# Per-batch load semaphores with an ordered counter raised by the sync engine, in a three-block macaron kernel (FFN, Mamba, FFN)

A Trainium2 kernel in raw Bass, reviewed for correctness before it was run.

## The reference

~~~python
import numpy as np
import jax
import jax.numpy as jnp
def _softmax(x, axis=-1):
    return jax.nn.softmax(x, axis=axis)
def _gelu(x):
    return jax.nn.gelu(x, approximate=True)
def _silu(x):
    return jax.nn.silu(x)
def _sigmoid(x):
    return jax.nn.sigmoid(x)
def _layernorm(x, axis=-1, eps=1e-05):
    m = jnp.mean(x, axis=axis, keepdims=True)
    v = jnp.var(x, axis=axis, keepdims=True)
    return (x - m) / jnp.sqrt(v + eps)
def _scatter_add(tgt, idx, src, axis=0):
    return tgt.at[idx].add(src)
def _segment_sum(src, seg, n):
    return jax.ops.segment_sum(src, seg, n)
kernel_name = 'mk_macaron_d1_jaxref_r4_9d2037'
def setup_inputs(seed: int=0):
    np.random.seed(seed)
    _w = jnp.asarray
    def _L0_attn_setup():
        import jax, jax.numpy as jnp
        import numpy as np
        B_, L_, D_, E_, N_, DR_, DC_ = (2, 512, 256, 512, 16, 64, 4)
        key = jax.random.key(seed)
        ks = jax.random.split(key, 12)
        s = lambda fan: 1.0 / np.sqrt(fan)
        inp = {}
        inp['resid'] = jax.random.normal(ks[0], (B_, L_, D_), jnp.float32)
        inp['norm_w'] = jnp.ones((D_,), jnp.float32)
        inp['skip_w'] = jax.random.normal(ks[1], (E_, D_), jnp.float32) * s(D_)
        inp['in_w'] = jax.random.normal(ks[2], (E_, D_), jnp.float32) * s(D_)
        inp['conv_w'] = jax.random.normal(ks[3], (E_, DC_), jnp.float32) * s(DC_)
        inp['conv_b'] = jax.random.normal(ks[4], (E_,), jnp.float32) * 0.1
        inp['wd1'] = jax.random.normal(ks[5], (DR_, E_), jnp.float32) * s(E_)
        inp['wd2'] = jax.random.uniform(ks[6], (E_, DR_), jnp.float32, -1.0, 1.0) * DR_ ** (-0.5)
        dt = jnp.exp(jax.random.uniform(ks[7], (E_,), jnp.float32) * (np.log(0.1) - np.log(0.001)) + np.log(0.001))
        dt = jnp.clip(dt, 0.0001, None)
        inp['wd2_b'] = dt + jnp.log(-jnp.expm1(-dt))
        inp['wB'] = jax.random.normal(ks[8], (N_, E_), jnp.float32) * s(E_)
        inp['wC'] = jax.random.normal(ks[9], (N_, E_), jnp.float32) * s(E_)
        inp['A_log'] = jnp.log(jnp.broadcast_to(jnp.arange(1, N_ + 1, dtype=jnp.float32), (E_, N_)))
        inp['W_D'] = jnp.ones((E_,), jnp.float32)
        inp['out_w'] = jax.random.normal(ks[10], (D_, E_), jnp.float32) * s(E_)
        return inp
    _L0_attn_in = _L0_attn_setup()
    def _L0_ffn_setup():
        import jax, jax.numpy as jnp
        import numpy as np
        B, S, DIM = (4, 1024, 256)
        BASE_COUPLING = 0.1
        NUM_CYCLES = 3
        def _gelu(x):
            return jax.nn.gelu(x, approximate=False)
        def _coupling_net(h, w1, b1, w2, b2, w3, b3, w4, b4):
            h = _gelu(h @ w1 + b1)
            h = _gelu(h @ w2 + b2)
            h = _gelu(h @ w3 + b3)
            return jax.nn.sigmoid(h @ w4 + b4)
        def _global_net(h, w1, b1, w2, b2, w3, b3):
            h = _gelu(h @ w1 + b1)
            h = _gelu(h @ w2 + b2)
            return jax.nn.sigmoid(h @ w3 + b3)
        def _twist(x):
            o_r, o_i, p_r, p_i = jnp.split(x, 4, axis=-1)
            return jnp.concatenate([p_r, -p_i, -o_r, o_i], axis=-1)
        key = jax.random.key(seed)
        ks = jax.random.split(key, 9)
        d = DIM
        def w(k, fan_in, fan_out):
            return jax.random.normal(k, (fan_in, fan_out), dtype=jnp.float32) / np.sqrt(fan_in).astype(np.float32)
        inp = {'x': jax.random.normal(ks[0], (B, S, d), dtype=jnp.float32)}
        cn_dims = [(d, d), (d, d // 2), (d // 2, d // 4), (d // 4, 1)]
        for i, (a, b) in enumerate(cn_dims):
            inp[f'cn_w{i + 1}'] = w(ks[1 + i], a, b)
            inp[f'cn_b{i + 1}'] = jnp.zeros((b,), dtype=jnp.float32)
        gc_dims = [(d, d // 2), (d // 2, d // 4), (d // 4, 1)]
        for i, (a, b) in enumerate(gc_dims):
            inp[f'gc_w{i + 1}'] = w(ks[5 + i], a, b)
            inp[f'gc_b{i + 1}'] = jnp.zeros((b,), dtype=jnp.float32)
        inp['adaptive_range'] = jnp.full((1,), 0.2, dtype=jnp.float32)
        return inp
    _L0_ffn_in = _L0_ffn_setup()
    _d = {'L0_attn_resid': _L0_attn_in['resid'], 'L0_attn_norm_w': _L0_attn_in['norm_w'], 'L0_attn_skip_w': _L0_attn_in['skip_w'], 'L0_attn_in_w': _L0_attn_in['in_w'], 'L0_attn_conv_w': _L0_attn_in['conv_w'], 'L0_attn_conv_b': _L0_attn_in['conv_b'], 'L0_attn_wd1': _L0_attn_in['wd1'], 'L0_attn_wd2': _L0_attn_in['wd2'], 'L0_attn_wd2_b': _L0_attn_in['wd2_b'], 'L0_attn_wB': _L0_attn_in['wB'], 'L0_attn_wC': _L0_attn_in['wC'], 'L0_attn_A_log': _L0_attn_in['A_log'], 'L0_attn_W_D': _L0_attn_in['W_D'], 'L0_attn_out_w': _L0_attn_in['out_w'], 'L0_ffn_cn_w1': _L0_ffn_in['cn_w1'], 'L0_ffn_cn_b1': _L0_ffn_in['cn_b1'], 'L0_ffn_cn_w2': _L0_ffn_in['cn_w2'], 'L0_ffn_cn_b2': _L0_ffn_in['cn_b2'], 'L0_ffn_cn_w3': _L0_ffn_in['cn_w3'], 'L0_ffn_cn_b3': _L0_ffn_in['cn_b3'], 'L0_ffn_cn_w4': _L0_ffn_in['cn_w4'], 'L0_ffn_cn_b4': _L0_ffn_in['cn_b4'], 'L0_ffn_gc_w1': _L0_ffn_in['gc_w1'], 'L0_ffn_gc_b1': _L0_ffn_in['gc_b1'], 'L0_ffn_gc_w2': _L0_ffn_in['gc_w2'], 'L0_ffn_gc_b2': _L0_ffn_in['gc_b2'], 'L0_ffn_gc_w3': _L0_ffn_in['gc_w3'], 'L0_ffn_gc_b3': _L0_ffn_in['gc_b3'], 'L0_ffn_adaptive_range': _L0_ffn_in['adaptive_range']}
    _x0 = _d['L0_attn_resid']
    _d['L0_attn_resid'] = jax.random.normal(jax.random.fold_in(jax.random.key(seed), 1), (4, 1024, 256), dtype=_x0.dtype)
    del _x0
    return _d
def reference(L0_attn_resid, L0_attn_norm_w, L0_attn_skip_w, L0_attn_in_w, L0_attn_conv_w, L0_attn_conv_b, L0_attn_wd1, L0_attn_wd2, L0_attn_wd2_b, L0_attn_wB, L0_attn_wC, L0_attn_A_log, L0_attn_W_D, L0_attn_out_w, L0_ffn_cn_w1, L0_ffn_cn_b1, L0_ffn_cn_w2, L0_ffn_cn_b2, L0_ffn_cn_w3, L0_ffn_cn_b3, L0_ffn_cn_w4, L0_ffn_cn_b4, L0_ffn_gc_w1, L0_ffn_gc_b1, L0_ffn_gc_w2, L0_ffn_gc_b2, L0_ffn_gc_w3, L0_ffn_gc_b3, L0_ffn_adaptive_range):
    def _L0_attn_ref(resid, norm_w, skip_w, in_w, conv_w, conv_b, wd1, wd2, wd2_b, wB, wC, A_log, W_D, out_w):
        import jax, jax.numpy as jnp
        import numpy as np
        B_, L_, D_, E_, N_, DR_, DC_ = (2, 512, 256, 512, 16, 64, 4)
        eps = 1e-05
        xn = resid * jax.lax.rsqrt(jnp.mean(resid * resid, axis=-1, keepdims=True) + eps) * norm_w
        skip = jnp.einsum('bld,ed->ble', xn, skip_w)
        x = jnp.einsum('bld,ed->ble', xn, in_w)
        Dc = conv_w.shape[1]
        L = x.shape[1]
        xp = jnp.pad(x, ((0, 0), (Dc - 1, 0), (0, 0)))
        xc = conv_b + sum((xp[:, k:k + L, :] * conv_w[:, k] for k in range(Dc)))
        x = jax.nn.silu(xc)
        delta = jax.nn.softplus(jnp.einsum('blr,er->ble', jnp.einsum('ble,re->blr', x, wd1), wd2) + wd2_b)
        Bm = jnp.einsum('ble,ne->bln', x, wB)
        Cm = jnp.einsum('ble,ne->bln', x, wC)
        A = -jnp.exp(A_log)
        def step(h, inp):
            xt, dt, bt, ct = inp
            h = jnp.exp(dt[:, :, None] * A) * h + (dt * xt)[:, :, None] * bt[:, None, :]
            y = jnp.einsum('ben,bn->be', h, ct)
            return (h, y)
        h0 = jnp.zeros((x.shape[0], A.shape[0], A.shape[1]), x.dtype)
        xs = (jnp.swapaxes(x, 0, 1), jnp.swapaxes(delta, 0, 1), jnp.swapaxes(Bm, 0, 1), jnp.swapaxes(Cm, 0, 1))
        _, ys = jax.lax.scan(step, h0, xs)
        y = jnp.swapaxes(ys, 0, 1) + W_D * x
        y = y * jax.nn.silu(skip)
        out = jnp.einsum('ble,de->bld', y, out_w)
        return resid + out
    def _L0_ffn_ref(x, cn_w1, cn_b1, cn_w2, cn_b2, cn_w3, cn_b3, cn_w4, cn_b4, gc_w1, gc_b1, gc_w2, gc_b2, gc_w3, gc_b3, adaptive_range):
        import jax, jax.numpy as jnp
        import numpy as np
        B, S, DIM = (4, 1024, 256)
        BASE_COUPLING = 0.1
        NUM_CYCLES = 3
        def _gelu(x):
            return jax.nn.gelu(x, approximate=False)
        def _coupling_net(h, w1, b1, w2, b2, w3, b3, w4, b4):
            h = _gelu(h @ w1 + b1)
            h = _gelu(h @ w2 + b2)
            h = _gelu(h @ w3 + b3)
            return jax.nn.sigmoid(h @ w4 + b4)
        def _global_net(h, w1, b1, w2, b2, w3, b3):
            h = _gelu(h @ w1 + b1)
            h = _gelu(h @ w2 + b2)
            return jax.nn.sigmoid(h @ w3 + b3)
        def _twist(x):
            o_r, o_i, p_r, p_i = jnp.split(x, 4, axis=-1)
            return jnp.concatenate([p_r, -p_i, -o_r, o_i], axis=-1)
        global_context = x.mean(axis=1, keepdims=True)
        gf = _global_net(global_context, gc_w1, gc_b1, gc_w2, gc_b2, gc_w3, gc_b3)
        out = x
        for _ in range(NUM_CYCLES):
            tf = _coupling_net(out, cn_w1, cn_b1, cn_w2, cn_b2, cn_w3, cn_b3, cn_w4, cn_b4)
            combined = 0.7 * gf + 0.3 * tf
            coupling = BASE_COUPLING + adaptive_range * (combined - 0.5) * 2.0
            out = out + coupling * _twist(out)
        return out
    x = L0_attn_resid
    x = x + 0.5 * _L0_ffn_ref(_layernorm(x, axis=-1), L0_ffn_cn_w1, L0_ffn_cn_b1, L0_ffn_cn_w2, L0_ffn_cn_b2, L0_ffn_cn_w3, L0_ffn_cn_b3, L0_ffn_cn_w4, L0_ffn_cn_b4, L0_ffn_gc_w1, L0_ffn_gc_b1, L0_ffn_gc_w2, L0_ffn_gc_b2, L0_ffn_gc_w3, L0_ffn_gc_b3, L0_ffn_adaptive_range)
    x = x + _L0_attn_ref(_layernorm(x, axis=-1), L0_attn_norm_w, L0_attn_skip_w, L0_attn_in_w, L0_attn_conv_w, L0_attn_conv_b, L0_attn_wd1, L0_attn_wd2, L0_attn_wd2_b, L0_attn_wB, L0_attn_wC, L0_attn_A_log, L0_attn_W_D, L0_attn_out_w)
    x = x + 0.5 * _L0_ffn_ref(_layernorm(x, axis=-1), L0_ffn_cn_w1, L0_ffn_cn_b1, L0_ffn_cn_w2, L0_ffn_cn_b2, L0_ffn_cn_w3, L0_ffn_cn_b3, L0_ffn_cn_w4, L0_ffn_cn_b4, L0_ffn_gc_w1, L0_ffn_gc_b1, L0_ffn_gc_w2, L0_ffn_gc_b2, L0_ffn_gc_w3, L0_ffn_gc_b3, L0_ffn_adaptive_range)
    return x
_drawn_inputs = setup_inputs
def setup_inputs(seed=0):
    import zlib
    import numpy as np
    out = dict(_drawn_inputs(seed))
    spreads = {'L0_attn_norm_w': (1.0, 0.2),
     'L0_attn_W_D': (1.0, 0.2),
     'L0_ffn_cn_b1': (0.0, 0.8),
     'L0_ffn_cn_b2': (0.0, 0.8),
     'L0_ffn_cn_b3': (0.0, 0.8),
     'L0_ffn_gc_b1': (0.0, 0.8),
     'L0_ffn_gc_b2': (0.0, 0.8)}
    factors = {'L0_attn_conv_b': 3.39,
     'L0_attn_wd1': 8.0,
     'L0_attn_wd2': 8.0,
     'L0_attn_wd2_b': 5.92,
     'L0_attn_wB': 3.635,
     'L0_attn_wC': 3.919,
     'L0_attn_A_log': 6.748,
     'L0_ffn_cn_w1': 7.502,
     'L0_ffn_cn_w2': 7.868,
     'L0_ffn_cn_w3': 6.311,
     'L0_ffn_cn_w4': 7.012,
     'L0_ffn_gc_w1': 8.0,
     'L0_ffn_gc_w2': 8.0,
     'L0_ffn_gc_w3': 5.693}
    for name, (base, spread) in spreads.items():
        noise = np.random.default_rng([zlib.crc32(name.encode()), seed]).standard_normal(out[name].shape)
        drawn = base * np.exp(spread * noise) if base else spread * noise
        out[name] = jnp.asarray(drawn.astype(out[name].dtype))
    for name, factor in factors.items():
        out[name] = (out[name] * factor).astype(out[name].dtype)
    return out
~~~

## The kernel before

This version failed with a semaphore race:

~~~text
SemaphoreRace: DVE (I-5671) waits for semaphore $100 load_x >= 16, which can be met by SP (I-52) (incremented it to 16) and also by SP (I-55) (incremented it to 64): on hardware the wait may pass after either.
~~~

~~~python
from contextlib import ExitStack
import concourse.bass as bass
from concourse import mybir
F32 = mybir.dt.float32
BF16 = mybir.dt.bfloat16
ALU = mybir.AluOpType
ACT = mybir.ActivationFunctionType
AX = mybir.AxisListType
P = 128
BATCH, SEQ, DIM = 4, 1024, 256
INNER, STATE, RANK, TAPS = 512, 16, 64, 4
EPS = 1e-5
KD = DIM // P
KE = INNER // P
TILES = BATCH * SEQ // P
BT = SEQ // P
BANK = 512
HALVES = SEQ // BANK
XROWS = RANK + 2 * STATE
H3 = 64
CYCLES = 3
W256 = {"in": (0, INNER), "skip": (INNER, INNER), "w1": (2 * INNER, DIM), "w2": (2 * INNER + DIM, P),
        "g1": (2 * INNER + DIM + P, P)}
W256_COLS = 2 * INNER + DIM + 2 * P
W512 = {"xproj": (0, XROWS), "out": (XROWS, DIM), "conv": (XROWS + DIM, TAPS)}
_o = XROWS + DIM + TAPS
W512.update({"conv_b": (_o, 1), "D": (_o + 1, 1), "dt_b": (_o + 2, 1), "A_log": (_o + 3, STATE)})
W512_COLS = _o + 3 + STATE
W128 = {"w3": (0, H3), "g2": (H3, H3), "w4": (2 * H3, P)}
_o = 2 * H3 + P
for _n, _w in (("b2", 1), ("gb1", 1), ("norm", KD), ("b1", KD), ("b3", 1), ("b4", 1), ("gb3", 1), ("ar", 1)):
    W128[_n] = (_o, _w)
    _o += _w
W128_COLS = _o
W64 = {"dt": (0, INNER), "g3": (INNER, P), "gb2": (INNER + P, 1)}
W64_COLS = INNER + P + 1
class Chain:
    def __init__(self, engine, sem, per_turn=0, turn=0):
        self.engine, self.sem, self.count, self.per_turn, self.turn = engine, sem, 0, per_turn, turn
    def __call__(self, instruction):
        self.count += 1
        instruction.then_inc(self.sem, 1)
        self.engine.wait_ge(self.sem, self.turn * self.per_turn + self.count)
    def end(self):
        assert self.count == self.per_turn, self.count
def ffn(nc, sems, mem, name, load_sem, store):
    GROUP = 2
    TURNS = BATCH // GROUP
    GT = GROUP * BT
    STEPS = CYCLES * GROUP
    VEC_CHAIN = 1 + 1 + 3
    x_tok, w256, w128, w64 = mem["x_tok"], mem["w256"], mem["w128"], mem["w64"]
    ident, sign = mem["ident"], mem["sign"]
    with ExitStack() as ctx:
        sb = lambda n, s, d=F32: ctx.enter_context(nc.sbuf_tensor(f"{name}_{n}", s, d))
        sem = lambda n: ctx.enter_context(nc.semaphore(f"{name}_{n}"))
        bank = [ctx.enter_context(nc.psum_tensor(f"{name}_bank{i}", [P, BANK], F32)) for i in range(8)]
        stats = sb("stats", [P, GT, 6])
        scratch = sb("scratch", [P, 1])
        moments = sb("moments", [P, GT, 2])
        std = sb("std", [P, GT])
        rstd = sb("rstd", [P, GT])
        z_tok = sb("z_tok", [P, 4, DIM])
        state = sb("state", [P, KD, GROUP * SEQ])
        total = sb("total", [P, KD, GROUP])
        g1 = sb("g1", [P, GROUP])
        g2 = sb("g2", [H3, GROUP])
        gt = sb("gt", [P, GROUP])
        base = sb("base", [P, GROUP])
        slope = sb("slope", [P, 1])
        half_b4 = sb("half_b4", [P, 2])
        h1 = sb("h1", [P, KD, SEQ])
        h2 = sb("h2", [P, SEQ])
        h3 = sb("h3", [P, BANK])
        th = sb("th", [P, SEQ])
        couple = sb("couple", [P, SEQ])
        turned = sb("turned", [P, KD, SEQ])
        moments_ready, std_ready, z_ready = sem("moments"), sem("std"), sem("z")
        tr_ready, state_in, total_ready = sem("tr"), sem("state_in"), sem("total")
        pe_g, act_g, base_ready = sem("pe_g"), sem("act_g"), sem("base")
        l1_done, l2_done, l3_done, l4_done = sem("l1"), sem("l2"), sem("l3"), sem("l4")
        h1_ready, h2_ready, h3_ready, th_ready = sem("h1r"), sem("h2r"), sem("h3r"), sem("thr")
        updated, back_ready, back_added = sem("updated"), sem("back"), sem("added")
        vec, vec2, stored = sem("vec"), sem("vec2"), sem("stored")
        block = ctx.enter_context(nc.Block())
        def w(t, table, key, k=None):
            o, n = table[key]
            return t[:, k, o:o + n] if k is not None else t[:, o:o + n]
        @block.vector
        def _(dve):
            if load_sem is not None:
                dve.wait_ge(load_sem["weights"], 64)
            nc.vector.tensor_scalar(half_b4[:, 0:1], w(w128, W128, "b4"), 0.5, None, ALU.mult)
            nc.vector.tensor_scalar(half_b4[:, 1:2], w(w128, W128, "gb3"), 0.5, None, ALU.mult)
            nc.vector.tensor_scalar(slope[:, :], w(w128, W128, "ar"), sign[:, 0:1], 0.3, ALU.mult, ALU.mult)\
                .then_inc(vec2, 1)
            with dve.Fori(0, TURNS) as g:
                chain = Chain(dve, vec, VEC_CHAIN, g)
                for t in range(GT):
                    if load_sem is not None and t % BT == 0:
                        dve.wait_ge(load_sem["x"], (g * GROUP + t // BT + 1) * 16)
                    last = nc.vector.bn_stats(stats[:, t, :], x_tok[:, g * GT + t, :])
                chain(last)
                nc.vector.memset(scratch[:, :], 0.0)
                for t in range(GT):
                    last = nc.vector.bn_aggr(moments[:, t, :], stats[:, t, :])
                last.then_inc(moments_ready, 1)
                dve.wait_ge(std_ready, g + 1)
                chain(nc.vector.reciprocal(rstd[:, :], std[:, :]))
                for t in range(GT):
                    if t >= 4:
                        dve.wait_ge(tr_ready, g * GT + t - 3)
                    nc.vector.tensor_scalar(z_tok[:, t % 4, :], x_tok[:, g * GT + t, :], moments[:, t, 0:1],
                                            rstd[:, t:t + 1], ALU.subtract, ALU.mult).then_inc(z_ready, 1)
                dve.wait_ge(state_in, (g + 1) * GT // 2)
                nc.vector.tensor_reduce(total[:, :, :], state[:, :, :].rearrange("p k (b n) -> p k b n", b=GROUP),
                                        AX.X, ALU.add).then_inc(total_ready, 1)
                dve.wait_ge(act_g, (g + 1) * 3)
                chain(nc.vector.tensor_scalar(base[:, :], gt[:, :], w(w128, W128, "ar"), 0.7, ALU.mult, ALU.mult))
                chain(nc.vector.tensor_scalar(gt[:, :], base[:, :], 0.1, None, ALU.add))
                chain(nc.vector.tensor_scalar(base[:, :], gt[:, :], sign[:, 0:1], None, ALU.mult))
                chain.end()
                steps = Chain(dve, updated, STEPS * HALVES * 5, g)
                for s in range(STEPS):
                    b = s % GROUP
                    for h in range(HALVES):
                        c = slice(h * BANK, (h + 1) * BANK)
                        cs = slice(b * SEQ + h * BANK, b * SEQ + (h + 1) * BANK)
                        dve.wait_ge(th_ready, (g * STEPS + s) * HALVES + h + 1)
                        steps(nc.vector.tensor_scalar(couple[:, c], th[:, c], slope[:, 0:1], base[:, b:b + 1],
                                                      ALU.mult, ALU.add))
                        nc.vector.tensor_tensor(turned[:, 0, c], couple[:, c], state[:, 1, cs], ALU.mult)\
                            .then_inc(updated, 1)
                        nc.vector.tensor_tensor(turned[:, 1, c], couple[:, c], state[:, 0, cs], ALU.mult)\
                            .then_inc(updated, 1)
                        steps.count += 2
                        dve.wait_ge(updated, g * steps.per_turn + steps.count)
                        nc.vector.tensor_tensor(state[:, 0, cs], state[:, 0, cs], turned[:, 0, c], ALU.add)\
                            .then_inc(updated, 1)
                        nc.vector.tensor_tensor(state[:, 1, cs], state[:, 1, cs], turned[:, 1, c], ALU.subtract)\
                            .then_inc(updated, 1)
                        steps.count += 2
                steps.end()
                for t in range(GT // 2):
                    dve.wait_ge(back_ready, g * (GT // 2) + t + 1)
                    nc.vector.scalar_tensor_tensor(
                        x_tok[:, bass.ds(g * GT + 2 * t, 2), :],
                        bank[t % 4][:, :].rearrange("p (a d) -> p a d", a=2), 0.5,
                        x_tok[:, bass.ds(g * GT + 2 * t, 2), :], ALU.mult, ALU.add).then_inc(back_added, 1)
        @block.tensor
        def _(pe):
            if load_sem is not None:
                pe.wait_ge(load_sem["weights"], 64)
                pe.wait_ge(load_sem["ident"], 2)
            with pe.Fori(0, TURNS) as g:
                for t in range(GT):
                    if t % 2 == 0 and t >= 8:
                        pe.wait_ge(state_in, g * (GT // 2) + t // 2 - 3)
                    pe.wait_ge(z_ready, g * GT + t + 1)
                    for k in range(KD):
                        o = (2 * k + t % 2) * P
                        last = nc.tensor.transpose(bank[t // 2 % 4][:, o:o + P], z_tok[:, t % 4, k * P:(k + 1) * P],
                                                   ident[:, :])
                    last.then_inc(tr_ready, 1)
                pe.wait_ge(total_ready, g + 1)
                for k in range(KD):
                    last = nc.tensor.matmul(bank[7][:, 0:GROUP], w(w256, W256, "g1", k), total[:, k, :],
                                            start=k == 0, stop=k == KD - 1)
                last.then_inc(pe_g, 1)
                pe.wait_ge(act_g, g * 3 + 1)
                nc.tensor.matmul(bank[6][0:H3, 0:GROUP], w(w128, W128, "g2"), g1[:, :], start=True, stop=True)\
                    .then_inc(pe_g, 1)
                pe.wait_ge(act_g, g * 3 + 2)
                nc.tensor.matmul(bank[5][:, 0:GROUP], w(w64, W64, "g3"), g2[:, :], start=True, stop=True)\
                    .then_inc(pe_g, 1)
                def layer1(s, h, m):
                    b = s % GROUP
                    if s > 0:
                        pe.wait_ge(h1_ready, (g * STEPS + s - 1) * 4 + h * 2 + m + 1)
                    else:
                        pe.wait_ge(state_in, (g + 1) * (GT // 2))
                    if s >= GROUP:
                        pe.wait_ge(updated, g * STEPS * HALVES * 5 + ((s - GROUP) * HALVES + h + 1) * 5)
                    for k in range(KD):
                        o = W256["w1"][0] + m * P
                        last = nc.tensor.matmul(bank[h * 2 + m][:, :], w256[:, k, o:o + P],
                                                state[:, k, b * SEQ + h * BANK:b * SEQ + (h + 1) * BANK],
                                                start=k == 0, stop=k == KD - 1)
                    last.then_inc(l1_done, 1)
                def layer2(s, h):
                    pe.wait_ge(h1_ready, (g * STEPS + s) * 4 + h * 2 + 2)
                    if s > 0 and h == 0:
                        pe.wait_ge(th_ready, (g * STEPS + s) * HALVES)
                    if s > 0 and h == 1:
                        pe.wait_ge(h2_ready, (g * STEPS + s) * HALVES)
                    for k in range(KD):
                        last = nc.tensor.matmul(bank[4 + h][:, :], w(w256, W256, "w2", k),
                                                h1[:, k, h * BANK:(h + 1) * BANK], start=k == 0, stop=k == KD - 1)
                    last.then_inc(l2_done, 1)
                def layer3(s):
                    pe.wait_ge(h2_ready, (g * STEPS + s) * HALVES + 2)
                    for h in range(HALVES):
                        last = nc.tensor.matmul(bank[6][h * H3:(h + 1) * H3, :], w(w128, W128, "w3"),
                                                h2[:, h * BANK:(h + 1) * BANK], start=True, stop=True)
                    last.then_inc(l3_done, 1)
                def layer4(s):
                    pe.wait_ge(h3_ready, g * STEPS + s + 1)
                    for h in range(HALVES):
                        o = W128["w4"][0]
                        last = nc.tensor.matmul(bank[7 if h == 0 else 4][:, :],
                                                w128[h * H3:(h + 1) * H3, o:o + P],
                                                h3[h * H3:(h + 1) * H3, :], start=True, stop=True)
                    last.then_inc(l4_done, 1)
                pe.wait_ge(act_g, g * 3 + 3)
                for s in range(STEPS + 1):
                    if s < STEPS:
                        layer1(s, 0, 0)
                    if s > 0:
                        layer3(s - 1)
                    if s < STEPS:
                        layer1(s, 0, 1)
                    if s > 0:
                        layer4(s - 1)
                    if s < STEPS:
                        layer1(s, 1, 0)
                        layer1(s, 1, 1)
                        layer2(s, 0)
                        layer2(s, 1)
                for t in range(GT):
                    if t % 2 == 0:
                        if t >= 8:
                            pe.wait_ge(back_added, g * (GT // 2) + t // 2 - 3)
                        b, h = t // BT, t % BT * P // BANK
                        pe.wait_ge(updated, g * STEPS * HALVES * 5 + ((STEPS - GROUP + b) * HALVES + h + 1) * 5)
                    for k in range(KD):
                        o = (t % 2) * DIM + k * P
                        last = nc.tensor.transpose(bank[t // 2 % 4][:, o:o + P], state[:, k, t * P:(t + 1) * P],
                                                   ident[:, :])
                    if t % 2:
                        last.then_inc(back_ready, 1)
                pe.wait_ge(back_added, (g + 1) * (GT // 2))
        @block.scalar
        def _(act):
            if load_sem is not None:
                act.wait_ge(load_sem["weights"], 64)
            act.wait_ge(vec2, 1)
            with act.Fori(0, TURNS) as g:
                act.wait_ge(moments_ready, g + 1)
                nc.scalar.activation(std[:, :], moments[:, :, 1], ACT.Sqrt, bias=mem["eps"][:, 0:1])\
                    .then_inc(std_ready, 1)
                for t in range(GT // 2):
                    act.wait_ge(tr_ready, g * GT + 2 * t + 2)
                    nc.scalar.activation(state[:, :, 2 * t * P:2 * (t + 1) * P],
                                         bank[t % 4][:, :].rearrange("p (k n) -> p k n", k=KD),
                                         ACT.Copy).then_inc(state_in, 1)
                act.wait_ge(pe_g, g * 3 + 1)
                nc.scalar.activation(g1[:, :], bank[7][:, 0:GROUP], ACT.Gelu, bias=w(w128, W128, "gb1"),
                                     scale=1.0 / SEQ).then_inc(act_g, 1)
                act.wait_ge(pe_g, g * 3 + 2)
                nc.scalar.activation(g2[:, :], bank[6][0:H3, 0:GROUP], ACT.Gelu, bias=w64[:, W64["gb2"][0]:][:, 0:1])\
                    .then_inc(act_g, 1)
                act.wait_ge(pe_g, g * 3 + 3)
                nc.scalar.activation(gt[:, :], bank[5][:, 0:GROUP], ACT.Tanh, bias=half_b4[:, 1:2], scale=0.5)\
                    .then_inc(act_g, 1)
                def gelu1(s, h, m):
                    act.wait_ge(l1_done, (g * STEPS + s) * 4 + h * 2 + m + 1)
                    o = W128["b1"][0] + m
                    nc.scalar.activation(h1[:, m, h * BANK:(h + 1) * BANK], bank[h * 2 + m][:, :], ACT.Gelu,
                                         bias=w128[:, o:o + 1]).then_inc(h1_ready, 1)
                def gelu2(s, h):
                    act.wait_ge(l2_done, (g * STEPS + s) * HALVES + h + 1)
                    nc.scalar.activation(h2[:, h * BANK:(h + 1) * BANK], bank[4 + h][:, :], ACT.Gelu,
                                         bias=w(w128, W128, "b2")).then_inc(h2_ready, 1)
                def gelu3(s):
                    act.wait_ge(l3_done, g * STEPS + s + 1)
                    nc.scalar.activation(h3[:, :], bank[6][:, :], ACT.Gelu, bias=w(w128, W128, "b3"))\
                        .then_inc(h3_ready, 1)
                def tanh4(s, h):
                    act.wait_ge(l4_done, g * STEPS + s + 1)
                    if s > 0:
                        act.wait_ge(updated, g * STEPS * HALVES * 5 + ((s - 1) * HALVES + h + 1) * 5)
                    nc.scalar.activation(th[:, h * BANK:(h + 1) * BANK], bank[7 if h == 0 else 4][:, :], ACT.Tanh,
                                         bias=half_b4[:, 0:1], scale=0.5).then_inc(th_ready, 1)
                for s in range(STEPS + 1):
                    if s < STEPS:
                        gelu1(s, 0, 0)
                    if s > 0:
                        gelu3(s - 1)
                    if s < STEPS:
                        gelu1(s, 0, 1)
                    if s > 0:
                        tanh4(s - 1, 0)
                        tanh4(s - 1, 1)
                    if s < STEPS:
                        gelu1(s, 1, 0)
                        gelu1(s, 1, 1)
                        gelu2(s, 0)
                        gelu2(s, 1)
        if store is not None:
            @block.sync
            def _(sp):
                with sp.Fori(0, TURNS) as g:
                    sp.wait_ge(back_added, (g + 1) * (GT // 2))
                    sp.dma_start(store[:, bass.ds(g * GT, GT), :], x_tok[:, bass.ds(g * GT, GT), :])\
                        .then_inc(stored, 16)
                sp.wait_ge(stored, TURNS * 16)
def setup(nc, mem, load_sem, ins):
    x_tok = mem["x_tok"]
    with nc.Block() as block:
        @block.sync
        def _(sp):
            for b in range(BATCH):
                sp.dma_start(x_tok[:, b * BT:(b + 1) * BT, :], ins["x"][:, b * BT:(b + 1) * BT, :])\
                    .then_inc(load_sem["x"], 16)
        @block.scalar
        def _(act):
            for n in ("w256", "w128", "w64", "w512"):
                act.dma_start(mem[n][...], ins[n]).then_inc(load_sem["weights"], 16)
        @block.vector
        def _(dve):
            nc.vector.memset(mem["eps"][:, :], EPS)
            nc.vector.memset(mem["sign"][0:H3, :], 1.0)
            nc.vector.memset(mem["sign"][H3:P, :], -1.0)
        @block.gpsimd
        def _(pool):
            nc.gpsimd.memset(mem["ident"][:, :], 0.0).then_inc(load_sem["ident"], 1)
            nc.gpsimd.memset(mem["select"][:, :, :], 0.0).then_inc(load_sem["select"], 1)
            pool.wait_ge(load_sem["ident"], 1)
            nc.gpsimd.affine_select(out=mem["ident"][:, :], in_=mem["ident"][:, :], compare_op=ALU.not_equal,
                                    fill=1.0, base=0, pattern=[[-1, P]], channel_multiplier=1)\
                .then_inc(load_sem["ident"], 1)
            for a in range(3):
                pool.wait_ge(load_sem["select"], a + 1)
                nc.gpsimd.affine_select(out=mem["select"][:, :, :], in_=mem["select"][:, :, :],
                                        compare_op=ALU.not_equal, fill=1.0, base=-32 * a,
                                        pattern=[[-1, 2 * STATE], [0, P]], channel_multiplier=1)\
                    .then_inc(load_sem["select"], 1)
def mamba(nc, mem):
    x_tok, w256, w512, w64, w128 = mem["x_tok"], mem["w256"], mem["w512"], mem["w64"], mem["w128"]
    ident, select, eps = mem["ident"], mem["select"], mem["eps"]
    HT = BANK // P
    with ExitStack() as ctx:
        sb = lambda n, s, d=F32: ctx.enter_context(nc.sbuf_tensor(f"m_{n}", s, d))
        sem = lambda n: ctx.enter_context(nc.semaphore(f"m_{n}"))
        bank = [ctx.enter_context(nc.psum_tensor(f"m_bank{i}", [P, BANK], F32)) for i in range(8)]
        stats = sb("stats", [P, BT, 6])
        scratch = sb("scratch", [P, 1])
        moments = sb("moments", [P, BT, 2])
        root = sb("root", [P, 2, BT])
        inverse = sb("inverse", [P, 2, BT])
        square = sb("square", [P, 2, BT])
        z_tok = sb("z_tok", [P, 2, DIM])
        xn_tok = sb("xn_tok", [P, 2, DIM])
        xn = sb("xn", [P, KD, SEQ])
        negA = sb("negA", [P, KE, STATE])
        expA = sb("expA", [P, KE, STATE])
        conv = sb("conv", [P, KE, TAPS + 1])
        pre = sb("pre", [P, KE, TAPS - 1 + BANK])
        acc = sb("acc", [P, 2, BANK])
        th = sb("th", [P, 2, BANK])
        gate = sb("gate", [P, KE, BANK])
        x = sb("x", [P, KE, BANK])
        rank = sb("rank", [RANK, BANK])
        part = sb("part", [96, BANK])
        mid = sb("mid", [96, BANK], BF16)
        parts = sb("parts", [96, BANK], BF16)
        delta = sb("delta", [P, KE, BANK])
        dx = sb("dx", [P, KE, BANK])
        brow = sb("brow", [P, 2, BANK])
        u = sb("u", [P, 2, KE, BANK])
        hid = sb("hid", [P, 2, KE, BANK])
        carry = sb("carry", [P, STATE, KE])
        hc = sb("hc", [P, 2, KE, BANK])
        y = hid
        v, e, u1, ln = hc[:, 0], hc[:, 1], hid[:, 0], hid[:, 1]
        load = {n: sem(n) for n in (
            "negA", "moments", "inv", "root", "xn_ready", "tr", "xn_in", "skip_done", "in_done", "tanh_g",
            "gate", "pre", "conv", "tanh_x", "x", "xproj", "parts", "rank", "dt_done", "v", "e", "u1", "ln", "delta", "abs", "carry",
            "dx", "b_done", "c_done", "brow", "u", "a", "scan", "hc", "y_part", "y", "out", "added", "pool", "dve",
            "actc")}
        S = load
        block = ctx.enter_context(nc.Block())
        N = STATE
        def col(key, c, n=1):
            o = W512[key][0]
            return w512[:, c, o:o + n]
        CH = 4 + 3 * BT + HALVES * (KE * 3 + 4 + 2 + KE + 1)
        @block.scalar
        def _(act):
            actc = Chain(act, S["actc"])
            o = W512["A_log"][0]
            actc(nc.scalar.activation(expA[:, :, :], w512[:, :, o:o + STATE], ACT.Exp))
            nc.scalar.mul(negA[:, :, :], expA[:, :, :], -1.0).then_inc(S["negA"], 1)
            act.wait_ge(S["negA"], 1)
            with act.Fori(0, BATCH) as b:
                act.wait_ge(S["moments"], 2 * b + 1)
                nc.scalar.activation(root[:, 0, :], moments[:, :, 1], ACT.Sqrt, bias=eps[:, 0:1]).then_inc(S["root"], 1)
                act.wait_ge(S["moments"], 2 * b + 2)
                nc.scalar.activation(root[:, 1, :], square[:, 1, :], ACT.Sqrt, bias=eps[:, 0:1]).then_inc(S["root"], 1)
                for t in range(BT):
                    act.wait_ge(S["tr"], b * BT + t + 1)
                    for k in range(KD):
                        o = W128["norm"][0] + k
                        last = nc.scalar.activation(xn[:, k, t * P:(t + 1) * P],
                                                    bank[t % 4][:, k * P:(k + 1) * P], ACT.Copy,
                                                    scale=w128[:, o:o + 1])
                    last.then_inc(S["xn_in"], 1)
                for h in range(HALVES):
                    i = b * HALVES + h
                    for c in range(KE):
                        act.wait_ge(S["skip_done"], i * KE + c + 1)
                        if c >= 2:
                            act.wait_ge(S["gate"], i * KE + c - 1)
                        nc.scalar.activation(th[:, c % 2, :], bank[c % 2][:, :], ACT.Tanh, scale=0.5)\
                            .then_inc(S["tanh_g"], 1)
                    for c in range(KE):
                        act.wait_ge(S["in_done"], i * KE + c + 1)
                        nc.scalar.activation(pre[:, c, TAPS - 1:TAPS - 1 + BANK], bank[2 + c % 2][:, :], ACT.Copy)\
                            .then_inc(S["pre"], 1)
                    for c in range(KE):
                        act.wait_ge(S["conv"], i * KE + c + 1)
                        nc.scalar.activation(th[:, c % 2, :], acc[:, c % 2, :], ACT.Tanh).then_inc(S["tanh_x"], 1)
                    act.wait_ge(S["xproj"], i + 1)
                    nc.scalar.activation(rank[:, :], bank[4][0:RANK, :], ACT.Copy).then_inc(S["rank"], 1)
                    for c in range(KE):
                        act.wait_ge(S["dt_done"], i * KE + c + 1)
                        nc.scalar.activation(v[:, c, :], bank[c][:, :], ACT.Identity, bias=col("dt_b", c))\
                            .then_inc(S["v"], 1)
                    act.wait_ge(S["v"], (i + 1) * KE)
                    nc.scalar.activation(ln[:, :, :], v[:, :, :], ACT.Abs).then_inc(S["abs"], 1)
                    act.wait_ge(S["abs"], i + 1)
                    nc.scalar.activation(e[:, :, :], ln[:, :, :], ACT.Exp, scale=-1.0).then_inc(S["e"], 1)
                    act.wait_ge(S["u1"], i + 1)
                    nc.scalar.activation(ln[:, :, :], u1[:, :, :], ACT.Ln).then_inc(S["ln"], 1)
                    act.wait_ge(S["delta"], i + 1)
                    for n in range(N):
                        j = i * N + n
                        act.wait_ge(S["b_done"], j + 1)
                        if n >= 2:
                            act.wait_ge(S["u"], j - 1)
                        nc.scalar.activation(brow[:, n % 2, :], bank[6][:, :], ACT.Copy).then_inc(S["brow"], 1)
                        for c in range(KE):
                            if n > 0 or c >= 2:
                                act.wait_ge(S["scan"], j * KE + c - 1)
                            nc.scalar.activation(bank[4 + c % 2][:, :], delta[:, c, :], ACT.Exp,
                                                 scale=negA[:, c, n:n + 1]).then_inc(S["a"], 1)
        @block.gpsimd
        def _(pool):
            with pool.Fori(0, BATCH) as b:
                for h in range(HALVES):
                    i = b * HALVES + h
                    pool.wait_ge(S["delta"], i + 1)
                    nc.gpsimd.tensor_tensor(dx[:, :, :], delta[:, :, :], x[:, :, :], ALU.mult).then_inc(S["dx"], 1)
                    pool.wait_ge(S["dx"], i + 1)
                    for n in range(N):
                        j = i * N + n
                        pool.wait_ge(S["brow"], j + 1)
                        if n >= 2:
                            pool.wait_ge(S["scan"], (j - 1) * KE)
                        nc.gpsimd.tensor_tensor(u[:, n % 2, :, :], dx[:, :, :],
                                                brow[:, n % 2, :].unsqueeze(1).to_broadcast([P, KE, BANK]),
                                                ALU.mult).then_inc(S["u"], 1)
        @block.vector
        def _(dve):
            o = W512["conv"][0]
            nc.vector.tensor_scalar(conv[:, :, :], w512[:, :, o:o + TAPS + 1], 0.5, None, ALU.mult)\
                .then_inc(S["pool"], 1)
            dve.wait_ge(S["pool"], 1)
            with dve.Fori(0, BATCH) as b:
                chain = Chain(dve, S["dve"], CH, b)
                for t in range(BT):
                    last = nc.vector.bn_stats(stats[:, t, :], x_tok[:, b * BT + t, :])
                chain(last)
                nc.vector.memset(scratch[:, :], 0.0)
                for t in range(BT):
                    last = nc.vector.bn_aggr(moments[:, t, :], stats[:, t, :])
                last.then_inc(S["moments"], 1)
                dve.wait_ge(S["root"], 2 * b + 1)
                chain(nc.vector.reciprocal(inverse[:, 0, :], root[:, 0, :]))
                chain(nc.vector.tensor_tensor(square[:, 0, :], inverse[:, 0, :], inverse[:, 0, :], ALU.mult))
                nc.vector.tensor_tensor(square[:, 1, :], square[:, 0, :], moments[:, :, 1], ALU.mult)\
                    .then_inc(S["moments"], 1)
                dve.wait_ge(S["root"], 2 * b + 2)
                chain(nc.vector.reciprocal(inverse[:, 1, :], root[:, 1, :]))
                for t in range(BT):
                    chain(nc.vector.tensor_scalar(z_tok[:, t % 2, :], x_tok[:, b * BT + t, :], moments[:, t, 0:1],
                                                  inverse[:, 0, t:t + 1], ALU.subtract, ALU.mult))
                    if t >= 2:
                        dve.wait_ge(S["tr"], b * BT + t - 1)
                    chain(nc.vector.tensor_scalar(xn_tok[:, t % 2, :], z_tok[:, t % 2, :], inverse[:, 1, t:t + 1],
                                                  None, ALU.mult))
                    chain(nc.vector.tensor_tensor(x_tok[:, b * BT + t, :], x_tok[:, b * BT + t, :],
                                                  z_tok[:, t % 2, :], ALU.add))
                for h in range(HALVES):
                    i = b * HALVES + h
                    for c in range(KE):
                        dve.wait_ge(S["tanh_g"], i * KE + c + 1)
                        nc.vector.scalar_tensor_tensor(gate[:, c, :], th[:, c % 2, :], 1.0, bank[c % 2][:, :],
                                                       ALU.add, ALU.mult).then_inc(S["gate"], 1)
                    if h == 0:
                        chain(nc.vector.memset(pre[:, :, 0:TAPS - 1], 0.0))
                    for c in range(KE):
                        a = acc[:, c % 2, :]
                        dve.wait_ge(S["pre"], i * KE + c + 1)
                        if c >= 2:
                            dve.wait_ge(S["tanh_x"], i * KE + c - 1)
                        chain(nc.vector.tensor_scalar(a, pre[:, c, 0:BANK], conv[:, c, 0:1],
                                                      conv[:, c, TAPS:TAPS + 1], ALU.mult, ALU.add))
                        for k in range(1, TAPS):
                            op = nc.vector.scalar_tensor_tensor(a, pre[:, c, k:k + BANK], conv[:, c, k:k + 1], a,
                                                                ALU.mult, ALU.add)
                            if k < TAPS - 1:
                                chain(op)
                            else:
                                op.then_inc(S["conv"], 1)
                        dve.wait_ge(S["tanh_x"], i * KE + c + 1)
                        nc.vector.scalar_tensor_tensor(x[:, c, :], th[:, c % 2, :], 1.0, a, ALU.add, ALU.mult)\
                            .then_inc(S["x"], 1)
                    if h == 0:
                        chain(nc.vector.tensor_copy(pre[:, :, 0:TAPS - 1], pre[:, :, BANK:BANK + TAPS - 1]))
                    R = slice(RANK, XROWS)
                    dve.wait_ge(S["xproj"], i + 1)
                    dve.wait_ge(S["rank"], i + 1)
                    chain(nc.vector.tensor_copy(parts[R, :], bank[4][R, :]))
                    chain(nc.vector.tensor_tensor(part[R, :], bank[4][R, :], parts[R, :], ALU.subtract))
                    chain(nc.vector.tensor_copy(mid[R, :], part[R, :]))
                    chain(nc.vector.tensor_copy(parts[0:32, :], mid[R, :]))
                    nc.vector.tensor_tensor(parts[32:64, :], part[R, :], mid[R, :], ALU.subtract)\
                        .then_inc(S["parts"], 1)
                    dve.wait_ge(S["e"], i + 1)
                    nc.vector.tensor_scalar(u1[:, :, :], e[:, :, :], 1.0, None, ALU.add).then_inc(S["u1"], 1)
                    dve.wait_ge(S["ln"], i + 1)
                    chain(nc.vector.scalar_tensor_tensor(e[:, :, :], u1[:, :, :], -1.0, e[:, :, :],
                                                         ALU.add, ALU.subtract))
                    chain(nc.vector.tensor_tensor(e[:, :, :], ln[:, :, :], e[:, :, :], ALU.subtract))
                    nc.vector.scalar_tensor_tensor(delta[:, :, :], v[:, :, :], 0.0, e[:, :, :], ALU.max, ALU.add)\
                        .then_inc(S["delta"], 1)
                    if h > 0:
                        dve.wait_ge(S["carry"], (b + 1) * N)
                    for n in range(N + 1):
                        j = i * N + n
                        if n < N:
                            dve.wait_ge(S["u"], j + 1)
                            if n >= 2:
                                dve.wait_ge(S["hc"], j - 1)
                            for c in range(KE):
                                dve.wait_ge(S["a"], j * KE + c + 1)
                                nc.vector.tensor_tensor_scan(
                                    hid[:, n % 2, c, :], bank[4 + c % 2][:, :], u[:, n % 2, c, :],
                                    0.0 if h == 0 else carry[:, n, c:c + 1], ALU.mult, ALU.add)\
                                    .then_inc(S["scan"], 1)
                        if n > 0:
                            m = n - 1
                            dve.wait_ge(S["scan"], j * KE)
                            dve.wait_ge(S["c_done"], j)
                            if m >= 2:
                                dve.wait_ge(S["y_part"], j - 2)
                            nc.vector.tensor_tensor(hc[:, m % 2, :, :], hid[:, m % 2, :, :],
                                                    bank[7][:, :].unsqueeze(1).to_broadcast([P, KE, BANK]),
                                                    ALU.mult).then_inc(S["hc"], 1)
                            if h == 0:
                                nc.vector.tensor_copy(carry[:, m, :], hid[:, m % 2, :, BANK - 1])\
                                    .then_inc(S["carry"], 1)
                    dve.wait_ge(S["y_part"], (i + 1) * N)
                    dve.wait_ge(S["hc"], (i + 1) * N)
                    for c in range(KE):
                        chain(nc.vector.scalar_tensor_tensor(y[:, 0, c, :], x[:, c, :], col("D", c), bank[c][:, :],
                                                             ALU.mult, ALU.add))
                        nc.vector.scalar_tensor_tensor(y[:, 1, c, :], y[:, 0, c, :], 0.5, gate[:, c, :],
                                                       ALU.mult, ALU.mult).then_inc(S["y"], 1)
                    for t in range(HT):
                        dve.wait_ge(S["out"], i * HT + t + 1)
                        at = b * BT + h * HT + t
                        nc.vector.tensor_tensor(x_tok[:, at, :], x_tok[:, at, :], bank[4 + t % 2][:, 0:DIM],
                                                ALU.add).then_inc(S["added"], 1)
                assert chain.count == CH, chain.count
        @block.tensor
        def _(pe):
            with pe.Fori(0, BATCH) as b:
                for t in range(BT):
                    pe.wait_ge(S["dve"], b * CH + 4 + 3 * t + 2)
                    if t >= 4:
                        pe.wait_ge(S["xn_in"], b * BT + t - 3)
                    for k in range(KD):
                        last = nc.tensor.transpose(bank[t % 4][:, k * P:(k + 1) * P],
                                                   xn_tok[:, t % 2, k * P:(k + 1) * P], ident[:, :])
                    last.then_inc(S["tr"], 1)
                pe.wait_ge(S["xn_in"], (b + 1) * BT)
                for h in range(HALVES):
                    i = b * HALVES + h
                    cols = slice(h * BANK, (h + 1) * BANK)
                    for c in range(KE):
                        if c >= 2:
                            pe.wait_ge(S["gate"], i * KE + c - 1)
                        for k in range(KD):
                            o = W256["skip"][0] + c * P
                            last = nc.tensor.matmul(bank[c % 2][:, :], w256[:, k, o:o + P], xn[:, k, cols],
                                                    start=k == 0, stop=k == KD - 1)
                        last.then_inc(S["skip_done"], 1)
                    for c in range(KE):
                        if c >= 2:
                            pe.wait_ge(S["pre"], i * KE + c - 1)
                        for k in range(KD):
                            o = W256["in"][0] + c * P
                            last = nc.tensor.matmul(bank[2 + c % 2][:, :], w256[:, k, o:o + P], xn[:, k, cols],
                                                    start=k == 0, stop=k == KD - 1)
                        last.then_inc(S["in_done"], 1)
                    for c in range(KE):
                        pe.wait_ge(S["x"], i * KE + c + 1)
                        last = nc.tensor.matmul(bank[4][0:XROWS, :], col("xproj", c, XROWS), x[:, c, :],
                                                start=c == 0, stop=c == KE - 1)
                    last.then_inc(S["xproj"], 1)
                    pe.wait_ge(S["rank"], i + 1)
                    pe.wait_ge(S["gate"], (i + 1) * KE)
                    for c in range(KE):
                        nc.tensor.matmul(bank[c][:, :], w64[:, c * P:(c + 1) * P], rank[:, :], start=True, stop=True)\
                            .then_inc(S["dt_done"], 1)
                    pe.wait_ge(S["parts"], i + 1)
                    pe.wait_ge(S["v"], (i + 1) * KE)
                    for n in range(N + 1):
                        j = i * N + n
                        if n < N:
                            if n > 0:
                                pe.wait_ge(S["brow"], j)
                            nc.tensor.matmul(bank[6][:, :], select[:, n, :], parts[:, :], start=True, stop=True)\
                                .then_inc(S["b_done"], 1)
                            if n > 0:
                                pe.wait_ge(S["hc"], j)
                            nc.tensor.matmul(bank[7][:, :], select[:, STATE + n, :], parts[:, :],
                                             start=True, stop=True).then_inc(S["c_done"], 1)
                        if n > 0:
                            m = n - 1
                            pe.wait_ge(S["hc"], j)
                            for c in range(KE):
                                last = nc.tensor.matmul(bank[c][:, :], ident[:, :], hc[:, m % 2, c, :],
                                                        start=m == 0, stop=m == N - 1)
                            last.then_inc(S["y_part"], 1)
                    pe.wait_ge(S["y"], (i + 1) * KE)
                    for t in range(HT):
                        if t >= 2:
                            pe.wait_ge(S["added"], i * HT + t - 1)
                        for c in range(KE):
                            last = nc.tensor.matmul(bank[4 + t % 2][:, 0:DIM], y[:, 1, c, t * P:(t + 1) * P],
                                                    col("out", c, DIM), start=c == 0, stop=c == KE - 1)
                        last.then_inc(S["out"], 1)
                    pe.wait_ge(S["added"], (i + 1) * HT)
def build(nc, x_in, w256_in, w512_in, w128_in, w64_in, out):
    with ExitStack() as ctx:
        sb = lambda n, s, d=F32: ctx.enter_context(nc.sbuf_tensor(n, s, d))
        mem = {
            "x_tok": sb("x_tok", [P, TILES, DIM]),
            "w256": sb("w256", [P, KD, W256_COLS]),
            "w512": sb("w512", [P, KE, W512_COLS]),
            "w128": sb("w128", [P, W128_COLS]),
            "w64": sb("w64", [RANK, W64_COLS]),
            "ident": sb("ident", [P, P]),
            "select": sb("select", [96, 2 * STATE, P], BF16),
            "sign": sb("sign", [P, 1]),
            "eps": sb("eps", [P, 1]),
        }
        load_sem = {n: ctx.enter_context(nc.semaphore(f"load_{n}")) for n in ("x", "weights", "ident", "select")}
        ins = {
            "x": x_in.rearrange("b (t p) d -> p (b t) d", p=P),
            "w256": w256_in.rearrange("(k p) f -> p k f", p=P),
            "w512": w512_in.rearrange("(k p) f -> p k f", p=P),
            "w128": w128_in, "w64": w64_in,
        }
        setup(nc, mem, load_sem, ins)
        ffn(nc, None, mem, "f1", load_sem, None)
        mamba(nc, mem)
        ffn(nc, None, mem, "f2", None, out.rearrange("b (t p) d -> p (b t) d", p=P))
def kernel(**inputs):
    import numpy as np
    import concourse.bacc as bacc
    from concourse.bass_utils import run_bass_kernel_spmd
    a = {n: np.asarray(v) for n, v in inputs.items()}
    f = lambda n: a["L0_ffn_" + n]
    m = lambda n: a["L0_attn_" + n]
    col = lambda v: v.reshape(-1, 1)
    rows = lambda v, n: np.broadcast_to(v.reshape(1, -1), (n, v.size))
    arrays = {
        "x_in": m("resid"),
        "w256_in": np.concatenate([m("in_w").T, m("skip_w").T, f("cn_w1"), f("cn_w2"), f("gc_w1")], axis=1),
        "w512_in": np.concatenate([m("wd1").T, m("wB").T, m("wC").T, m("out_w").T, m("conv_w"), col(m("conv_b")),
                                   col(m("W_D")), col(m("wd2_b")), m("A_log")], axis=1),
        "w128_in": np.concatenate([
            f("cn_w3"), f("gc_w2"), np.broadcast_to(np.concatenate([f("cn_w4")] * 2, axis=0), (P, P)),
            col(f("cn_b2")), col(f("gc_b1")), m("norm_w").reshape(KD, P).T, f("cn_b1").reshape(KD, P).T,
            col(np.concatenate([f("cn_b3")] * 2)), rows(f("cn_b4"), P), rows(f("gc_b3"), P),
            rows(f("adaptive_range"), P)], axis=1),
        "w64_in": np.concatenate([m("wd2").T, np.broadcast_to(f("gc_w3"), (H3, P)), col(f("gc_b2"))], axis=1),
    }
    arrays = {n: np.ascontiguousarray(v) for n, v in arrays.items()}
    nc = bacc.Bacc("TRN2", target_bir_lowering=False, num_devices=1)
    args = [nc.dram_tensor(n, v.shape, mybir.dt.from_np(v.dtype), kind="ExternalInput").ap()
            for n, v in arrays.items()]
    out = nc.dram_tensor("out", arrays["x_in"].shape, F32, kind="ExternalOutput").ap()
    build(nc, *args, out)
    return run_bass_kernel_spmd(nc, [arrays], core_ids=[0]).results[0]["out"]
~~~

## The change

The four input loads of `x_tok` each get a semaphore of their own (`x0` to `x3`), because DMAs may complete in any order. In the first FFN block the sync engine waits for these in batch order and raises `load_x` by one after each. The vector engine's looped wait then reads a plain count of batches that have landed. The rest of the kernel is unchanged, and early batches can still start while later ones load.

~~~diff
--- before.py
+++ after.py
@@ -97,9 +97,9 @@
             with dve.Fori(0, TURNS) as g:
                 chain = Chain(dve, vec, VEC_CHAIN, g)
                 for t in range(GT):
                     if load_sem is not None and t % BT == 0:
-                        dve.wait_ge(load_sem["x"], (g * GROUP + t // BT + 1) * 16)
+                        dve.wait_ge(load_sem["x"], g * GROUP + t // BT + 1)
                     last = nc.vector.bn_stats(stats[:, t, :], x_tok[:, g * GT + t, :])
                 chain(last)
                 nc.vector.memset(scratch[:, :], 0.0)
                 for t in range(GT):
@@ -295,8 +295,14 @@
                         gelu1(s, 1, 0)
                         gelu1(s, 1, 1)
                         gelu2(s, 0)
                         gelu2(s, 1)
+        if load_sem is not None:
+            @block.sync
+            def _(sp):
+                for b in range(BATCH):
+                    sp.wait_ge(load_sem[f"x{b}"], 16)
+                    sp.sem_inc(load_sem["x"], 1)
         if store is not None:
             @block.sync
             def _(sp):
                 with sp.Fori(0, TURNS) as g:
@@ -310,9 +316,9 @@
         @block.sync
         def _(sp):
             for b in range(BATCH):
                 sp.dma_start(x_tok[:, b * BT:(b + 1) * BT, :], ins["x"][:, b * BT:(b + 1) * BT, :])\
-                    .then_inc(load_sem["x"], 16)
+                    .then_inc(load_sem[f"x{b}"], 16)
         @block.scalar
         def _(act):
             for n in ("w256", "w128", "w64", "w512"):
                 act.dma_start(mem[n][...], ins[n]).then_inc(load_sem["weights"], 16)
@@ -657,9 +663,9 @@
             "select": sb("select", [96, 2 * STATE, P], BF16),
             "sign": sb("sign", [P, 1]),
             "eps": sb("eps", [P, 1]),
         }
-        load_sem = {n: ctx.enter_context(nc.semaphore(f"load_{n}")) for n in ("x", "weights", "ident", "select")}
+        load_sem = {n: ctx.enter_context(nc.semaphore(f"load_{n}")) for n in ("x", "x0", "x1", "x2", "x3", "weights", "ident", "select")}
         ins = {
             "x": x_in.rearrange("b (t p) d -> p (b t) d", p=P),
             "w256": w256_in.rearrange("(k p) f -> p k f", p=P),
             "w512": w512_in.rearrange("(k p) f -> p k f", p=P),
~~~

## The check

The check is the build for the chip, then a run in the instruction-level simulator with its race detector on. The run must end, and the outputs must be finite and agree with the reference within bounds. The ways it can end:

A. it passes
B. a data race: two accesses to the same memory (SBUF, PSUM or DRAM) that nothing orders, a PSUM bank conflict among them
C. a semaphore race: a wait that different increments can meet, or an increment or clear that is not ordered with a wait and can change what the wait sees
D. deadlock or hang: instructions wait on each other for ever, whether the build finds the cycle, the simulator stops, or the run times out
E. NaN or inf turns up in an output or on the way
F. wrong values: finite, but they differ from the reference by more than the check allows
G. a read of memory that was never written or still holds another tile's data, or an access out of bounds
H. the build refuses the kernel: no space, an operand or instruction that the hardware rules do not allow, or a check of the builder such as low-precision accumulation
I. the chip stops the program with an error

## The review, before the run

**The new handshake.** Each `load_sem[f"x{b}"]` has one DMA worth 16 and one waiter at 16, so no other DMA can meet that wait. SP then runs `sp.sem_inc(load_sem["x"], 1)` in program order, four times.

DVE waits for `g * GROUP + t // BT + 1`, which is 1 and 2 for g=0, then 3 and 4 for g=1. Only SP raises `load_x`, one step at a time, so count n always means batches 0 to n-1 have landed. The order runs from DMA to SP wait to SP increment to DVE read.

SP waits on nothing but DMAs, so it cannot join a cycle. The first FFN has `store=None` and the second has `load_sem=None`, so neither block defines a second `block.sync` body. The only new builder surface is `sem_inc` and four more semaphores, about 50 live at most.

**Other DMA semaphores.** `weights` takes 4×16 and is waited on at 64. `stored` takes 2×16 and is waited on at 32. Both waits need every increment, so completion order does not matter.

**FFN counts.**
- `VEC_CHAIN` is 5, and there are five chain calls. `updated` gets 6·2·5 = 60 per turn, matching `steps.per_turn`.
- Banks 0–3: layer1 waits for `h1_ready` of the previous step, or for `state_in` at s=0.
- Bank 4 alternates between layer2 and layer4. Layer3's `h2_ready` wait and layer2's `th_ready` wait cover both directions.
- Bank 5 is held by `h2_ready`. Bank 6 is held by `h3_ready` through layer4. Bank 7 is held by `th_ready` in the next layer2.
- Reuse of `h1`, `h2` and `h3` is safe because PE completes in order. `th` is guarded by `updated`.
- The back transposes wait for `updated` of the right batch and half. PE ends each turn on `back_added`.

**Mamba counts.**
- CH = 28 + 2·23 = 74. The calls are 28 + 2·22 + 2, also 74.
- PE's `b * CH + 4 + 3 * t + 2` is the `xn_tok` op.
- `u`, `brow`, `hid`, `hc` and banks 4–7 each have a wait on the reader two slots (or one slot) back.
- `b(n)` is issued before `c(n)` waits for `hc(n-1)`, so scan n can proceed and there is no cycle.
- The aliases `v`, `e`, `u1`, `ln` and `y` over `hc` and `hid` are separated by the `delta`, `u`, `y_part` and PE-order waits.
- ACT and DVE do not read bank 4 together, because DVE waits for `rank`.

**Least trusted place.** In half 0, `tensor_copy(carry[:, m, :], hid[:, m % 2, :, BANK - 1])` follows the `hc` op. Two iterations of `hid` slots later, the scan overwrites that slot after waiting only for `S["hc"]`, not for `S["carry"]`. This is a write after a read on one in-order engine. The Trainium skill's VectorE page measures stale data for same-engine reads after writes, which is the opposite direction. A strict detector could still object.

**Initialisation.** `sign`, `eps` and `select` rest on the barrier between blocks. The first DVE ops already read `sign` before the wait that failed earlier, and nothing was reported there. `pre`'s halo is zeroed in half 0 and copied for half 1. All 96 rows of `parts` are written.

**Space.** The persistent tiles take about 63 KB per partition and Mamba about 121 KB, which fits. PSUM is exactly eight banks, released between blocks.

**Numerics.**
- The tanh forms of sigmoid and silu expand correctly: the coupling is 0.1 + ar·(0.7·tg + 0.3·tt).
- The twist signs match `sign` and the final subtract.
- Log1p keeps relative accuracy for tiny `e` through `ln(u1) - ((u1-1) - e)`, which matters because A reaches about -1.3e8.
- The three bf16 parts of B and C carry about 24 bits.
- `exp` of large negative arguments goes to 0.

Chances: A 0.73, B 0.09, C 0.05, D 0.02, E 0.01, F 0.05, G 0.01, H 0.03, I 0.01.

Forecast: A

## The result

The version failed with a data race.

~~~text
RaceCondition: Single-core race (core 0)
WRITE(m_hid) without proper synchronization with prior op READ(m_hid) which is DVE instruction #341, but this WRITE is only synchronized with DVE instructions through #340.
Prior Instruction I-2837 : DVE TensorCopy out=[dt.float32@m_carry_set:[[64, 128], [1, 4]]] in=[dt.float32@m_hid_set+511:[[4096, 128], [512, 4]]]  update:S[m_carry]++1
Current Instruction I-2847 : DVE TensorScalarPtr wait:S[m_a]>=R[DVE_tmp_2844] out=[dt.float32@m_hid_set:[[4096, 128], [1, 512]]] in=[dt.float32@m_bank4_set:[[512, 128], [1, 512]], 0, dt.float32@m_u_set:[[4096, 128], [1, 512]]] op0=AluOpType.mult reverse0=False op1=AluOpType.add reverse1=False apply_transpose=False is_tensor_scalar_addr=False is_scalar_tensor_tensor=True is_tensor_tensor_scan=True negate_second_output=False  update:S[m_scan]++1
~~~

## The repair

A later version passed the same check. Against the failing version:

~~~diff
--- before.py
+++ after.py
@@ -558,15 +558,15 @@
                         if n > 0:
                             m = n - 1
                             dve.wait_ge(S["scan"], j * KE)
+                            if h == 0:
+                                nc.vector.tensor_copy(carry[:, m, :], hid[:, m % 2, :, BANK - 1])\
+                                    .then_inc(S["carry"], 1)
                             dve.wait_ge(S["c_done"], j)
                             if m >= 2:
                                 dve.wait_ge(S["y_part"], j - 2)
                             nc.vector.tensor_tensor(hc[:, m % 2, :, :], hid[:, m % 2, :, :],
                                                     bank[7][:, :].unsqueeze(1).to_broadcast([P, KE, BANK]),
                                                     ALU.mult).then_inc(S["hc"], 1)
-                            if h == 0:
-                                nc.vector.tensor_copy(carry[:, m, :], hid[:, m % 2, :, BANK - 1])\
-                                    .then_inc(S["carry"], 1)
                     dve.wait_ge(S["y_part"], (i + 1) * N)
                     dve.wait_ge(S["hc"], (i + 1) * N)
                     for c in range(KE):
~~~

## Which parts matter

Each of these was run through the same check:

- only the part of the repair at lines 561 to 561 (from `dve.wait_ge(S["c_done"], j)`) of the failing version: failed with a data race ("RaceCondition: Single-core race (core 0) / WRITE(m_carry) without proper synchronization with prior op WRITE(m_carry) which is DVE instruction #340, but this WRITE is only synchronized with DVE instructions through #337. / Prior Instruction I-2835 : DVE TensorCopy wait:S[m_scan]>=R[DVE_tmp_2816] out=[dt.float32@m_carry_set:[[64, 128], [1, 4]]] in=[dt.float32@m_hid_set+511:[[4096, 128], [512, 4]]]  update:S[m_carry]++1")
- only the part of the repair at lines 567 to 569 (from `if h == 0:`) of the failing version: deadlocked ("DeadlockException: Deadlock detected! / simulate(): machine quiescent with 25 timeline(s) still parked — deadlock: /   core 0 I-1891: parked on SemWait { wait: SyncWait { sync_type: semaphore, id: 163, ant_name: Some("m_scan"), wait_mode: sem_ge_reg, wait_value: None, wait_reg: Some("Activation_tmp_1888") }, receive_overhead_ns: 8 }")

## Why

**The fault.** In half 0, each trip `n > 0` of the DVE loop ends with two reads of the same `hid` slot. The `hc` product reads it first and raises `S["hc"]`. Then `nc.vector.tensor_copy(carry[:, m, :], hid[:, m % 2, :, BANK - 1])` reads it and raises only `S["carry"]`. The next trip's scan writes that slot again, after `dve.wait_ge(S["hc"], j - 1)`. Nothing in half 0 waits for `S["carry"]`; its only waiter is the `if h > 0` line.

**Matching the message.** The copy writes `m_carry_set` at offset 0, so m = 0, and it belongs to trip n = 1. The scan writes `m_hid_set` at offset 0 from `m_bank4_set` with a literal initial value of 0. That is c = 0, slot 0, half 0. The first scan to rewrite slot 0 after that copy is in trip n = 2.

In DVE order, trips 0 and 1 issue four scans each, then the `hc` product for m = 0, then the copy for m = 0, then this scan. At n = 2 the wait asks for `hc` ≥ i·N + 1, which is exactly the m = 0 product. It proves completion through #340, the product. The copy is #341.

The other waits on this scan do not reach the copy. `S["u"]` leads through Pool to an earlier trip's scans. `S["a"]` at c = 0 leads through ACT to scans of trip 1. Both precede the copy.

**The repair.** The copy moves in front of the `hc` product, after `dve.wait_ge(S["scan"], j * KE)`, which still orders it behind the scans it reads. The product now follows the copy on DVE, so the existing `S["hc"]` wait covers both reads. No wait is added. This gives real ordering as far as a later DVE completion implies the earlier one, which is how the checker counts ("through #340").

**The parts.** The two parts are one move, and neither passes alone.

- Adding the early copy and keeping the late one makes two copies write the same `carry` columns. The early copy is #340. The late write is synchronised only through #337: the scan of n = 1, c = 3 waits for an `a` that itself required the n = 1 scans c = 0 and 1. The tool reports that write pair.
- Removing the late copy alone leaves no instruction that raises `S["carry"]`. In half 1, DVE code order puts `dve.wait_ge(S["carry"], (b + 1) * N)` before the half's scans. ACT's later exponentials wait on `S["scan"]` for those scans. The printed line shows a wait on `m_scan` whose register is named for Activation. That DVE is parked on `carry` follows from the code and is not in the printed line.

**The load change.** The per-batch load semaphores have no part in this race. The `carry` lines are identical in the earlier version, which was stopped by its `load_x` report. The repair keeps the new load code and passes.

**The batch.** The message does not name it, but counting DVE compute instructions from the start, setup and the first FFN included, makes the m = 0 copy of batch 0 number 341.

**Not settled.** Adding a `carry` wait before the scan, instead of moving the copy, is not run.

## On a chip

Nothing shown measures harm on a chip. The copy reads column 511 of each chunk, which the next scan of the first chunk writes last of 512. The skill pages call the DVE queue strict FIFO and measure stale same-engine reads only for a read after a write, so the checker may well be the only one to object.

## The review in hindsight

The review found the cause and chose another letter. It wrote that the scan overwrites the slot "after waiting only for `S["hc"]`, not for `S["carry"]`", called this the least trusted place, gave B 0.09 and forecast A.

The step that went wrong was the weight put on "This is a write after a read on one in-order engine." The sentence is true, and the review added that "A strict detector could still object", but it let engine order outweigh that. The kernel itself argues otherwise: `dve.wait_ge(S["hc"], j - 1)` is a DVE wait on a DVE read before a DVE write to the same slot. The copy is a second reader of that slot with no such wait.

"Two iterations of `hid` slots later" also overstated the distance. The copy for m = 0 sits at the end of trip 1 and the scan opens trip 2, so they are adjacent on DVE, waits and register work aside. The line saying that `hid` has "a wait on the reader two slots (or one slot) back" counted one reader where half 0 has two.

The review was right that the new load handshake is sound; the version that passed keeps it.

## What to carry to other kernels

For each reused buffer slot, list every reader, not just the main one, and check that the waits before the next write cover every one of them, on every engine. This checker wants a wait or an explicit drain even between two DVE instructions on the same bytes, for a write after a read as well. On one compute engine, issuing a side read before the instruction whose semaphore is already waited on, but after the wait for its own data, can cover it at no extra wait. When a run stops on its first error, unchanged code may still hold the next one.
